# A change to a kernel

A Trainium2 kernel in raw Bass. Each change is traced through the code before it is run; then its result is given, and at the end why.

## The inputs

From the reference program:

~~~python
kernel_name = 'mk_macaron_d1_jaxref_r8_c68d62'
_drawn_inputs = setup_inputs
def setup_inputs(seed: int=0):
    np.random.seed(seed)
    _w = jnp.asarray
    def _L0_attn_setup():
        import jax, jax.numpy as jnp
        import numpy as np
        SHIFTS = (-32, -16, -4, -1, 1, 4, 16, 32)
        LN_EPS = 1e-05
        key = jax.random.key(seed)
        k_x, k_g, k_v, k_gm, k_bt = jax.random.split(key, 5)
        B, L, D = (4, 512, 128)
        n = len(SHIFTS) + 1
        scale = 1.0 / np.sqrt(D)
        x = jax.random.normal(k_x, (B, L, D), dtype=jnp.float32)
        gate_W = jax.random.normal(k_g, (n * D, D), dtype=jnp.float32) * scale
        value_W = jax.random.normal(k_v, (D, D), dtype=jnp.float32) * scale
        gamma = jnp.ones((D,), dtype=jnp.float32)
        beta = jnp.zeros((D,), dtype=jnp.float32)
        return {'x': x, 'gate_W': gate_W, 'value_W': value_W, 'gamma': gamma, 'beta': beta}
    _L0_attn_in = _L0_attn_setup()
    def _L0_ffn_setup():
        import jax, jax.numpy as jnp
        import numpy as np
        HIDDEN = 128
        NUM_EXPERTS = 8
        TOP_K = 2
        key = jax.random.key(seed)
        k_x, k_r, k_w1, k_w2 = jax.random.split(key, 4)
        x = jax.random.normal(k_x, (4, 256, HIDDEN), dtype=jnp.float32)
        router_w = jax.random.normal(k_r, (NUM_EXPERTS, HIDDEN), dtype=jnp.float32) * HIDDEN ** (-0.5)
        w1 = jax.random.normal(k_w1, (NUM_EXPERTS, HIDDEN, 2 * HIDDEN), dtype=jnp.float32) * HIDDEN ** (-0.5)
        w2 = jax.random.normal(k_w2, (NUM_EXPERTS, 2 * HIDDEN, HIDDEN), dtype=jnp.float32) * (2 * HIDDEN) ** (-0.5)
        return {'x': x, 'router_w': router_w, 'w1': w1, 'w2': w2}
    _L0_ffn_in = _L0_ffn_setup()
    _d = {'L0_attn_x': _L0_attn_in['x'], 'L0_attn_gate_W': _L0_attn_in['gate_W'], 'L0_attn_value_W': _L0_attn_in['value_W'], 'L0_attn_gamma': _L0_attn_in['gamma'], 'L0_attn_beta': _L0_attn_in['beta'], 'L0_ffn_router_w': _L0_ffn_in['router_w'], 'L0_ffn_w1': _L0_ffn_in['w1'], 'L0_ffn_w2': _L0_ffn_in['w2']}
    _x0 = _d['L0_attn_x']
    _d['L0_attn_x'] = jax.random.normal(jax.random.fold_in(jax.random.key(seed), 1), (4, 1024, 128), dtype=_x0.dtype)
    del _x0
    return _d
def setup_inputs(seed=0):
    import zlib
    import numpy as np
    out = dict(_drawn_inputs(seed))
    spreads = {'L0_attn_gamma': (1.0, 0.2), 'L0_attn_beta': (0.0, 0.1)}
    factors = {}
    for name, (base, spread) in spreads.items():
        noise = np.random.default_rng([zlib.crc32(name.encode()), seed]).standard_normal(out[name].shape)
        drawn = base * np.exp(spread * noise) if base else spread * noise
        out[name] = jnp.asarray(drawn.astype(out[name].dtype))
    for name, factor in factors.items():
        out[name] = (out[name] * factor).astype(out[name].dtype)
    return out
~~~

## The kernel

This version passes the check below. Parts that the changes do not touch are left out, as marked.

~~~python
from contextlib import ExitStack
import concourse.bass as bass
from concourse import mybir
F32 = mybir.dt.float32
I32 = mybir.dt.int32
U32 = mybir.dt.uint32
ALU = mybir.AluOpType
ACT = mybir.ActivationFunctionType
AX_X = mybir.AxisListType.X
P = 128
# ... lines 11 to 16 stand in the diff
    FH = FF // P
    NS = len(SHIFTS)
    U = NS + 1
    HALO = max(SHIFTS)
    TPS = SEQ // P
    HALF = SEQ // 2
    HT = TPS // 2
    TOPK = 2
    TILES = TOPK * TPS + E - 1
    PAIRS = (TILES + 1) // 2
    NSEG = 2 * BATCH
    NG = NSEG * PAIRS
    CHUNKS = 4
    CT = 2 * PAIRS // CHUNKS
    NU, NTB, NY, NTH = 3, 2, 4, 4
    GROUPS = 4
# ... lines 33 to 48 stand in the diff
        return 2 if pair % PAIRS < PAIRS - 1 or TILES % 2 == 0 else 1
    x_tiles = x_in.rearrange("b s d -> (b s) d").rearrange("(n p) d -> p n d", p=P)
    out_tiles = out.rearrange("b s d -> (b s) d").rearrange("(n p) d -> p n d", p=P)
    rows = TILES * P
    xs = [nc.dram_tensor(f"xs{k}", (rows, D), F32, kind="Internal").ap() for k in range(2)]
    ys = [nc.dram_tensor(f"ys{k}", (rows, D), F32, kind="Internal").ap() for k in range(2)]
    xs_tiles = [a.rearrange("(n p) d -> p n d", p=P) for a in xs]
    ys_tiles = [a.rearrange("(n p) d -> p n d", p=P) for a in ys]
    with ExitStack() as ctx:
        def sb(name, shape, dt=F32):
            return ctx.enter_context(nc.sbuf_tensor(name, shape, dt))
        def psum(name, shape):
            return ctx.enter_context(nc.psum_tensor(name, shape, F32))
        def sem(name):
            return ctx.enter_context(nc.semaphore(name))
# ... lines 64 to 66 left out
        mixT = sb("mixT", [P, U, P])
        rt_raw = sb("rt_raw", [E, D])
# ... lines 69 to 74 left out
        zeros = sb("zeros", [P, 4 * P])
# ... lines 76 to 79 left out
        xn = sb("xn", [P, 2, TPS, D])
        xnT = sb("xnT", [P, 2, HALF])
        xn2 = sb("xn2", [P, TPS, D])
        xm = sb("xm", [P, 2, HALF])
        xg = sb("xg", [P, 2, 2 * PAIRS, D])
# ... lines 85 to 87 left out
        y = sb("y", [P, NY, 2, D])
        g = sb("g", [P, TOPK, TPS, D])
        th = sb("th", [P, NTH, SEQ])
        prod = sb("prod", [P, 2, SEQ])
        acc = sb("acc", [P, SEQ])
        v_pad = sb("v_pad", [P, SEQ + 2 * HALO])
        o_mix = sb("o_mix", [P, TPS, D])
# ... lines 95 to 103 stand in the diff
        m_cnt = sb("m_cnt", [P, E, TPS])
        incl = sb("incl", [P, E, TPS])
        full = sb("full", [P, E, TPS])
        need = sb("need", [P, 3, E])
        place = sb("place", [P, E, TPS])
        where = sb("where", [P, TOPK, E, TPS])
        slot_f = sb("slot_f", [P, TOPK, TPS])
        slot = sb("slot", [P, RING, TOPK, TPS], U32)
        wk = sb("wk", [P, RING, TOPK, TPS])
        past = sb("past", [1, 2 * PAIRS, E])
        of_tile = sb("of_tile", [1, 2 * PAIRS])
        expert = sb("expert", [1, 2, 2 * PAIRS], I32)
        ps_u = psum("ps_u", [P, NU, 512])
        ps_h = psum("ps_h", [P, 2, FH, P])
        ps_d = psum("ps_d", [P, 512])
        ps_t = psum("ps_t", [P, NTB, 512])
        ps_r = psum("ps_r", [P, 512])
        logits = ps_r[:, 0:TPS * E].rearrange("p (j e) -> p j e", e=E)
        ranks = ps_r[:, 64:128].rearrange("p (e j) -> p e j", e=E)
# ... lines 123 to 129 stand in the diff
        s_hturn, s_hread = sem("h_turned"), sem("h_copied")
        s_down, s_yread = sem("down_done"), sem("y_copied")
        s_ystore = [sem(f"y_stored_{r}") for r in range(NY)]
        s_xg = [[sem(f"rows_in_{k}_{c}") for c in range(CHUNKS)] for k in range(2)]
        s_scat = [sem(f"rows_scattered_{k}") for k in range(2)]
        s_gath = [sem(f"rows_gathered_{k}") for k in range(GROUPS)]
        s_link = sem("dve_link")
        s_xn, s_lgt, s_gap, s_tanh = sem("xn_ready"), sem("logits_ready"), sem("gap_ready"), sem("tanh_ready")
# ... lines 138 to 216 stand in the diff
                sp.wait_ge(s_scat[n % 2], 16 * TOPK * TPS * (n // 2 + 1))
                if n >= 2:
                    sp.wait_ge(s_turned, turn_at["x", (n - 1) * PAIRS - 1] + 1)
                for c in range(CHUNKS):
                    w = slice(c * CT, min((c + 1) * CT, TILES))
                    sp.dma_start(xg[:, n % 2, w, :], xs_tiles[n % 2][:, w, :]).then_inc(s_xg[n % 2][c], 16)
            def store_y(G):
                n, q = divmod(G, PAIRS)
                if n >= 2 and q == 0:
                    for k in range(GROUPS):
                        sp.wait_ge(s_gath[k], 16 * TOPK * TG * (n - 1))
                sp.wait_ge(s_yread, G + 1)
                t = tiles_of(G)
                sp.dma_start(ys_tiles[n % 2][:, 2 * q:2 * q + t, :], y[:, G % NY, 0:t, :]).then_inc(s_ystore[G % NY], 16)
            def store_out(n):
                for k in range(GROUPS):
                    sp.wait_ge(s_comb, n * GROUPS + k + 1)
# ... lines 234 to 244 stand in the diff
            sp.wait_ge(s_out, 16 * GROUPS * BATCH)
        @block.tensor
        def _(pe):
            held = {}
            def turn_bank(key):
                n = turn_at[key]
# ... lines 251 to 253 left out
            def product_bank(key):
                n = product_at[key]
                if n >= NU:
                    pe.wait_ge(s_uread, n - NU + 1)
                return ps_u[:, n % NU, :]
            def turn_rows(G):
                n, q = divmod(G, PAIRS)
                pe.wait_ge(s_xg[n % 2][2 * q // CT], 16 * (n // 2 + 1))
                if q == 0:
                    pe.wait_ge(s_exp, n + 1)
                held[G] = [pe.value_load(expert[0:1, n % 2, 2 * q + t:2 * q + t + 1], min_val=0, max_val=E - 1)
                           for t in range(tiles_of(G))]
                bank = turn_bank(("x", G))
                for t in range(tiles_of(G)):
                    i = pe.transpose(bank[:, t * P:(t + 1) * P], xg[:, n % 2, 2 * q + t, :], ident[:])
                i.then_inc(s_turned, 1)
            def up(G):
                pe.wait_ge(s_tevac, turn_at["x", G] + 1)
                if G == 0:
                    pe.wait_ge(s_w, 16 * (1 + FH))
                bank = product_bank(("up", G))
                for t in range(tiles_of(G)):
                    i = pe.matmul(bank[:, t * FF:(t + 1) * FF], xT[:, G % 2, t * P:(t + 1) * P],
                                  wts[:, bass.ds(held[G][t], 1), 0:FF], start=True, stop=True)
                i.then_inc(s_u, 1)
            def turn_h(G):
                pe.wait_ge(s_uread, product_at["up", G] + 1)
# ... lines 281 to 286 left out
            def down(G):
# ... lines 288 to 297 left out
            def turn_norm(n):
                for k in range(2):
                    pe.wait_ge(s_xn, 2 * n + k + 1)
                    bank = turn_bank(("route", n, k))
                    for j in range(HT):
                        i = pe.transpose(bank[:, j * P:(j + 1) * P], xn[:, n % 2, k * HT + j, :], ident[:])
                    i.then_inc(s_turned, 1)
            def router(n):
                if n:
                    pe.wait_ge(s_slot, n)
                for k in range(2):
                    pe.wait_ge(s_tevac, turn_at["route", n, k] + 1)
                    for j in range(HT):
                        i = pe.matmul(logits[:, k * HT + j, :], xnT[:, k, j * P:(j + 1) * P], rtT[:], start=True, stop=True)
                i.then_inc(s_lgt, 1)
            def rank(n):
                pe.wait_ge(s_cnt, n + 1)
                m = m_cnt[:].rearrange("p e j -> p (e j)")
                pe.matmul(ranks, later[:], m, start=True, stop=True)
                pe.matmul(totals, ones[:], m, start=True, stop=True).then_inc(s_rank, 1)
            def turn_mix_weights(r):
                if r == 0:
                    pe.wait_ge(s_mixw, 32)
                bank = turn_bank(("mixw", r))
                for k, u in enumerate(MIXW_ROUNDS[r]):
                    i = pe.transpose(bank[:, k * P:(k + 1) * P], mix_raw[:, u, :], ident[:])
                i.then_inc(s_turned, 1)
            def turn_norm2(s):
                for k in range(2):
                    pe.wait_ge(s_xn2, 2 * s + k + 1)
                    bank = turn_bank(("norm2", s, k))
                    for j in range(HT):
                        i = pe.transpose(bank[:, j * P:(j + 1) * P], xn2[:, k * HT + j, :], ident[:])
                    i.then_inc(s_turned, 1)
            def mix_unit(s, i):
                u, k = divmod(i, 2)
                pe.wait_ge(s_tevac, turn_at["norm2", s, k] + 1)
                bank = product_bank(("mix", s, i))
                pe.matmul(bank, mixT[:, u, :], xm[:, k, :], start=True, stop=True).then_inc(s_u, 1)
            def turn_mixed(s):
                pe.wait_ge(s_mixed, s + 1)
                for k in range(2):
                    bank = turn_bank(("mixed", s, k))
                    for j in range(HT):
                        c = (k * HT + j) * P
                        i = pe.transpose(bank[:, j * P:(j + 1) * P], acc[:, c:c + P], ident[:])
                    i.then_inc(s_turned, 1)
# ... lines 345 to 379 stand in the diff
                act.wait_ge(s_turned, turn_at[key] + 1)
                act.activation(dst, bank, ACT.Copy).then_inc(s_tevac, 1)
            def bank_of(key):
                return ps_t[:, turn_at[key] % NTB, :]
            def copy_rows(G):
                key, w = ("x", G), tiles_of(G) * P
                if G >= 2:
                    act.wait_ge(s_u, product_at["up", G - 2] + 1)
                copy_turned(key, xT[:, G % 2, 0:w], bank_of(key)[:, 0:w])
            def gelu(G):
                n, w = product_at["up", G], tiles_of(G)
                act.wait_ge(s_u, n + 1)
                if G >= 2:
                    act.wait_ge(s_hturn, G - 1)
                act.activation(h[:, G % 2, 0:w, :], ps_u[:, n % NU, 0:w * FF], ACT.Gelu).then_inc(s_uread, 1)
            def copy_y(G):
                w = tiles_of(G)
                act.wait_ge(s_down, G + 1)
                if G >= NY:
                    act.wait_ge(s_ystore[G % NY], 16 * (G // NY))
                act.activation(y[:, G % NY, 0:w, :], ps_d[:, 0:w * D], ACT.Copy).then_inc(s_yread, 1)
            def copy_norm(n):
                for k in range(2):
                    if n and k == 0:
                        act.wait_ge(s_lgt, n)
                    copy_turned(("route", n, k), xnT[:, k, :], bank_of(("route", n, k)))
            def gap_tanh(n):
                act.wait_ge(s_gap, n + 1)
                act.activation(top[:, 5, :], top[:, 4, :], ACT.Tanh, scale=0.5).then_inc(s_tanh, 1)
            def copy_norm2(s):
                for k in range(2):
                    if s and k == 0:
                        act.wait_ge(s_u, product_at["mix", s - 1, 2 * U - 1] + 1)
                    copy_turned(("norm2", s, k), xm[:, k, :], bank_of(("norm2", s, k)))
            def copy_mixed(s):
                for k in range(2):
                    if s and k == 0:
                        act.wait_ge(s_omix, s)
                    copy_turned(("mixed", s, k), o_mix[:, k * HT:(k + 1) * HT, :], bank_of(("mixed", s, k)))
            def unit(s, i):
# ... lines 420 to 433 left out
                used = NS * s + u - 1 - NTH
                if used >= 0 and k == 0:
                    act.wait_ge(s_gate, used + 1)
# ... lines 437 to 469 stand in the diff
            def link(t):
                nonlocal links
                links += 1
                t.then_inc(s_link, 1)
                dve.wait_ge(s_link, links)
            def copy_h(G):
                w = tiles_of(G)
                dve.wait_ge(s_hturn, G + 1)
                if G >= 2:
                    dve.wait_ge(s_down, G - 1)
                dve.tensor_copy(hT[:, G % 2, 0:w, :, :], ps_h[:, 0:w, :, :]).then_inc(s_hread, 1)
            def norm_stats(w, src, eps):
                for j in range(TPS):
                    t = dve.bn_stats(stats[:, w, j, :], src[:, j, :])
                link(t)
# ... lines 485 to 493 stand in the diff
                    if j % HT == HT - 1:
                        t.then_inc(ready, 1)
            def norm(n):
                b = seq_of(n)
                if n < BATCH:
                    dve.wait_ge(s_x[b], 16)
# ... lines 500 to 506 stand in the diff
                v1, r1, v2, r2, gap = (top[:, k, :] for k in range(5))
                k1, lg2, k2 = (pick[:, k, :, :] for k in range(3))
                s1, s2 = (chosen[:, k, :, :].rearrange("p e j -> p j e") for k in range(TOPK))
                by_e = order[:].unsqueeze(1).broadcast_to([P, TPS, E])
                dve.wait_ge(s_lgt, n + 1)
                link(dve.tensor_reduce(v1, logits, AX_X, ALU.max))
                link(dve.tensor_tensor(k1, logits, spread_e(v1), ALU.is_equal))
                link(dve.tensor_tensor(k1, k1, by_e, ALU.mult))
                link(dve.tensor_reduce(r1, k1, AX_X, ALU.max))
                link(dve.tensor_tensor(s1, k1, spread_e(r1), ALU.is_equal))
                link(dve.scalar_tensor_tensor(lg2, s1, BELOW_ALL, logits, ALU.mult, ALU.add))
# ... lines 518 to 525 left out
                dve.tensor_tensor(m_cnt[:], chosen[:, 0, :, :], chosen[:, 1, :, :], ALU.add).then_inc(s_cnt, 1)
            def places(n):
# ... lines 528 to 531 left out
                last = incl[:, :, TPS - 1:TPS].broadcast_to([P, E, TPS])
                link(dve.tensor_tensor(full[:], last, bounds[:].unsqueeze(1).broadcast_to([P, E, TPS]), ALU.is_gt))
                link(dve.tensor_reduce(tiles_, full[:], AX_X, ALU.add))
                link(dve.tensor_tensor_scan(ends, ones[:, 0:E], tiles_, 0.0, ALU.mult, ALU.add))
                link(dve.tensor_tensor(rows_, ends, tiles_, ALU.subtract))
                link(dve.scalar_tensor_tensor(place[:], rows_.unsqueeze(2).broadcast_to([P, E, TPS]), float(P), incl[:],
                                              ALU.mult, ALU.add))
                link(dve.tensor_tensor(place[:], place[:], ranks, ALU.add))
                link(dve.tensor_tensor(where[:], chosen[:], place[:].unsqueeze(1).broadcast_to([P, TOPK, E, TPS]), ALU.mult))
                link(dve.tensor_reduce(slot_f[:], where[:].rearrange("p k e j -> p k j e"), AX_X, ALU.add))
                dve.tensor_copy(slot[:, n % RING, :, :], slot_f[:]).then_inc(s_slot, 1)
                link(dve.tensor_tensor(past[:], need[0:1, 2, :].unsqueeze(1).broadcast_to([1, 2 * PAIRS, E]),
                                       tile_no[:].unsqueeze(2).broadcast_to([1, 2 * PAIRS, E]), ALU.is_le))
                link(dve.tensor_reduce(of_tile[:], past[:], AX_X, ALU.add))
                if n >= 2:
                    dve.wait_ge(s_turned, turn_at["x", (n - 1) * PAIRS - 1] + 1)
                dve.tensor_scalar(expert[:, n % 2, :], of_tile[:], float(E - 1), None, ALU.min).then_inc(s_exp, 1)
                dve.wait_ge(s_tanh, n + 1)
                dve.tensor_scalar(wk[:, n % RING, 0, :], top[:, 5, :], 0.25, 0.25, ALU.mult, ALU.add)
                link(dve.tensor_scalar(wk[:, n % RING, 1, :], top[:, 5, :], -0.25, 0.25, ALU.mult, ALU.add))
            def combine(n, k):
                dve.wait_ge(s_gath[k], 16 * TOPK * TG * (n + 1))
                for a in range(TOPK):
                    for j in range(k * TG, (k + 1) * TG):
                        xt = x_res[:, seq_of(n) * TPS + j, :]
                        t = dve.scalar_tensor_tensor(xt, g[:, a, j, :], wk[:, n % RING, a, j:j + 1], xt, ALU.mult, ALU.add)
                    if a == 0:
                        link(t)
                t.then_inc(s_comb, 1)
            def norm2(s):
                dve.wait_ge(s_comb, GROUPS * (s + 1))
# ... lines 563 to 569 stand in the diff
                    dve.wait_ge(s_turned, turn_at["mixed", s - 1, 1] + 1)
                vs = v_pad[:, HALO + SHIFTS[u - 1]:HALO + SHIFTS[u - 1] + SEQ]
                t = th[:, (NS * s + u - 1) % NTH, :]
                to = acc[:] if u == 1 else prod[:, u % 2, :]
                dve.scalar_tensor_tensor(to, t, 1.0, vs, ALU.add, ALU.mult).then_inc(s_gate, 1)
                if u > 1:
                    dve.wait_ge(s_gate, NS * s + u)
                    t = dve.tensor_tensor(acc[:], acc[:], prod[:, u % 2, :], ALU.add)
                    if u < NS:
                        link(t)
                    else:
                        t.then_inc(s_mixed, 1)
            def out_stats(s):
                dve.wait_ge(s_tevac, turn_at["mixed", s, 1] + 1)
                norm_stats(2, o_mix, 4 * LN_EPS)
            def out_add(s):
                for j in range(TPS):
                    t = dve.scalar_tensor_tensor(z_mix[:, j, :], o_mix[:, j, :], mv[:, 2, j, 0:1], gamma_b[:],
                                                 ALU.subtract, ALU.mult)
# ... lines 589 to 595 stand in the diff
                t.then_inc(s_omix, 1)
                dve.wait_ge(s_omix, s + 1)
            dve.memset(zeros[:], 0.0).then_inc(s_zeros, 1)
            for e in range(E):
                dve.memset(order[:, e:e + 1], float(E - e))
                dve.memset(bounds[:, e:e + 1], float(P * e))
            for i in range(2 * PAIRS):
                dve.memset(tile_no[:, i:i + 1], float(i))
            dve.memset(carry[:, :, 1:], 1.0)
# ... lines 605 to 636 stand in the diff
        def _(pool):
# ... lines 638 to 644 stand in the diff
                for j in range(TPS):
                    for k in range(TOPK):
                        pool.indirect_dma_start(
                            out=xs[n % 2], out_offset=bass.IndirectOffsetOnAxis(ap=slot[:, n % RING, k, j:j + 1], axis=0),
                            in_=xn[:, n % 2, j, :], in_offset=None).then_inc(s_scat[n % 2], 16)
            def gather(n):
                for r in range(NY):
                    pool.wait_ge(s_ystore[r], 16 * (n + 1) * (PAIRS // NY))
                for c in range(GROUPS):
                    if n:
                        pool.wait_ge(s_comb, (n - 1) * GROUPS + c + 1)
                    for j in range(c * TG, (c + 1) * TG):
                        for k in range(TOPK):
                            pool.indirect_dma_start(
# ... lines 659 to 665 stand in the diff
            pool.affine_select(out=later[:], in_=later[:], compare_op=ALU.is_ge, fill=0.0,
# ... lines 667 to 691 stand in the diff
    import concourse.bacc as _bacc
    from concourse import mybir as _mybir
    from concourse.bass_utils import run_bass_kernel_spmd as _run
    nc = _bacc.Bacc("TRN2", target_bir_lowering=False, num_devices=1)
    arrays, args = {}, []
    for name in _INS:
        a = _np.ascontiguousarray(inputs[name])
        arrays[f"in_{name}_dram"] = a
        args.append(nc.dram_tensor(f"in_{name}_dram", a.shape, _mybir.dt.from_np(a.dtype), kind="ExternalInput").ap())
    shape = arrays["in_L0_attn_x_dram"].shape
    args.append(nc.dram_tensor("out_0_dram", shape, _mybir.dt.float32, kind="ExternalOutput").ap())
# ... lines 703 to 705 left out
~~~

## The check

Each version is built for the chip and then run in the instruction-level simulator with its race detector on. The run must end, and the outputs must be finite and agree with the reference within bounds. A version can fail by a data race, a semaphore race, a deadlock, NaN or inf, wrong values, a read of memory that it has not written, or a refusal by the build. The simulator fills memory that was never written with NaN and refuses most reads of bytes that still belong to an earlier tile.

## Change 1, to the kernel above

~~~diff
--- before.py
+++ after.py
@@ -11,6 +11,7 @@
 SHIFTS = (0, -32, -16, -4, -1, 1, 4, 16, 32)
 LN_EPS = 1e-05
 BELOW_ALL = -3.0e38
+GUESS = float(0x5F3759DF)
 def macaron_program(nc, x_in, gate_W, value_W, gamma, beta, router_w, w1, w2, out):
     BATCH, SEQ, D = x_in.shape
     E, _, FF = w1.shape
@@ -33,16 +34,37 @@
     TG = TPS // GROUPS
     RING = 4
     assert D == P and FH == 2 and TPS == E == 8 and PAIRS % CHUNKS == 0 and PAIRS % NY == 0
-    TURN_STEP, NORM2_STEP, TURN2_STEP, OSTAT_STEP, OADD_STEP = 0, 0, 1, 1, 2
-    UNITS_AT = {2: 3, 3: 3, 4: 3, 5: 3, 6: 2, 7: 2, 8: 2, 9: 2}
-    GATES_AT = {4: (1,), 5: (2,), 6: (3,), 7: (4,), 8: (5,), 9: (6, 7), 10: (8,), 11: (9,)}
-    COMBINE_AT = {7: (0, 1), 8: (2, 3)}
+    COMBINE_AT = {4: (0,), 5: (1,), 7: (2,), 8: (3,)}
+    NORM2_STEP, TURN2_STEP = 8, 9
+    UNITS_FIRST = {9: 2, 10: 2, 11: 4}
+    UNITS_THEN = {0: 2, 1: 2, 2: 2, 3: 2, 4: 2, 5: 2}
+    GATES_FIRST = {11: (1,)}
+    GATES_THEN = {0: (2,), 1: (3,), 2: (4,), 3: (5,), 4: (6,), 5: (7,), 6: (8,), 7: (9,)}
+    TURN_STEP, OSTAT_STEP, OADD_STEP = 8, 8, 9
     MIXW_ROUNDS = (range(0, 4), range(4, 8), range(8, U))
     MIXW_AT = {4: 0, 5: 1, 6: 2}
-    def route_step(n):
-        return 3 if n >= 3 else 0
-    def units_before(q):
-        return sum(c for s, c in UNITS_AT.items() if s < q)
+    ROUTE_AT = [{}, {}, {}, {}]
+    for n in range(2, NSEG):
+        for k in range(4):
+            ROUTE_AT[k][(n - 2, k) if n < BATCH else ((n - 2, 10), (n - 2, 11), (n - 1, 0), (n - 1, 2))[k]] = n
+    MOVES = [("to", 0), ("to", 1), ("to", 2), ("from", 0), ("to", 3), ("from", 1)]
+    for n in range(BATCH, NSEG):
+        MOVES += [("from", n - 2), ("to", n)]
+    MOVES += [("from", NSEG - 2), ("from", NSEG - 1)]
+    def units_at(n, q):
+        if 0 <= n - 2 < BATCH and q in UNITS_THEN:
+            before = sum(UNITS_FIRST.values()) + sum(c for k, c in UNITS_THEN.items() if k < q)
+            return n - 2, range(before, before + UNITS_THEN[q])
+        if 0 <= n - 1 < BATCH and q in UNITS_FIRST:
+            before = sum(c for k, c in UNITS_FIRST.items() if k < q)
+            return n - 1, range(before, before + UNITS_FIRST[q])
+        return 0, range(0)
+    def gates_at(n, q):
+        if 0 <= n - 2 < BATCH and q in GATES_THEN:
+            return n - 2, GATES_THEN[q]
+        if 0 <= n - 1 < BATCH and q in GATES_FIRST:
+            return n - 1, GATES_FIRST[q]
+        return 0, ()
     def seq_of(n):
         return n % BATCH
     def tiles_of(pair):
@@ -95,9 +117,9 @@
         z_mix = sb("z_mix", [P, TPS, D])
         stats = sb("stats", [P, 3, TPS, 6])
         mv = sb("mv", [P, 3, TPS, 2])
-        veps = sb("veps", [P, 3, TPS])
+        veps = sb("veps", [P, TPS])
+        newton = sb("newton", [P, 2, TPS])
         rstd = sb("rstd", [P, 3, TPS])
-        m_half = sb("m_half", [P, TPS])
         top = sb("top", [P, 6, TPS])
         pick = sb("pick", [P, 3, TPS, E])
         chosen = sb("chosen", [P, TOPK, E, TPS])
@@ -123,7 +145,7 @@
         totals = ps_r[:, 128:192]
         s_x = [sem(f"x_in_{b}") for b in range(BATCH)]
         s_w, s_rt, s_mixw, s_gb = (sem(f"{k}_in") for k in ("weights", "router", "mix_weights", "gamma_beta"))
-        s_zeros, s_xs0 = sem("zeros_ready"), sem("xs_cleared")
+        s_zeros, s_xs0 = sem("zeros_ready"), [sem(f"xs_cleared_{k}") for k in range(2)]
         s_clear, s_ident, s_const = sem("consts_cleared"), sem("ident_ready"), sem("dve_consts_ready")
         s_turned, s_tevac = sem("turned"), sem("turned_copied")
         s_u, s_uread = sem("product_ready"), sem("product_read")
@@ -138,79 +160,60 @@
         s_cnt, s_rank, s_slot, s_exp = sem("choice_ready"), sem("ranks_ready"), sem("slots_ready"), sem("experts_ready")
         s_comb, s_xn2 = sem("combined"), sem("xn2_ready")
         s_gate, s_mixed, s_omix = sem("gate_used"), sem("mixed_ready"), sem("mix_added")
-        s_var, s_rstd = [sem(f"var_ready_{w}") for w in range(3)], [sem(f"rstd_ready_{w}") for w in range(3)]
         s_out = sem("out_stored")
         def x_seq(b):
             return x_res[:, b * TPS:(b + 1) * TPS, :]
         def turn_uses():
-            at, n = {}, 0
-            def use(key):
-                nonlocal n
-                at[key] = n
-                n += 1
-            use(("router", 0))
-            for k in range(2):
-                use(("route", 0, k))
-            for G in range(-2, NG + 2):
-                if 0 <= G + 2 < NG:
-                    use(("x", G + 2))
-                if G < 0:
-                    continue
-                n_, q = divmod(G, PAIRS)
-                for key in side_turns(n_, q):
-                    use(key)
-            return at
-        def side_turns(n, q):
-            if n == 0 and q in MIXW_AT:
-                yield ("mixw", MIXW_AT[q])
-            if q == TURN_STEP and 0 <= n - 3 < BATCH:
-                yield ("mixed", n - 3, 0)
-                yield ("mixed", n - 3, 1)
-            if q == TURN2_STEP and 0 <= n - 2 < BATCH:
-                yield ("norm2", n - 2, 0)
-                yield ("norm2", n - 2, 1)
-            if n + 1 < NSEG and q == route_step(n) + 1:
-                yield ("route", n + 1, 0)
-                yield ("route", n + 1, 1)
+            keys = [("router", 0)] + [("route", n, k) for n in range(2) for k in range(2)]
+            for n in range(NSEG):
+                keys += [("x", n * PAIRS), ("x", n * PAIRS + 1)]
+                for q in range(PAIRS):
+                    if q + 2 < PAIRS:
+                        keys.append(("x", n * PAIRS + q + 2))
+                    if n == 0 and q in MIXW_AT:
+                        keys.append(("mixw", MIXW_AT[q]))
+                    if q == TURN_STEP and 0 <= n - 2 < BATCH:
+                        keys += [("mixed", n - 2, 0), ("mixed", n - 2, 1)]
+                    if q == TURN2_STEP and 0 <= n - 1 < BATCH:
+                        keys += [("norm2", n - 1, 0), ("norm2", n - 1, 1)]
+                    if (n, q) in ROUTE_AT[1]:
+                        keys += [("route", ROUTE_AT[1][n, q], k) for k in range(2)]
+            return {key: i for i, key in enumerate(keys)}
         def product_uses():
-            at, n = {}, 0
-            for G in range(-2, NG + 2):
-                if 0 <= G + 1 < NG:
-                    at["up", G + 1] = n
-                    n += 1
-                if G < 0:
-                    continue
-                n_, q = divmod(G, PAIRS)
-                for i in side_units(n_, q):
-                    at["mix", n_ - 2, i] = n
-                    n += 1
-            return at
-        def side_units(n, q):
-            if 0 <= n - 2 < BATCH:
-                return range(units_before(q), units_before(q) + UNITS_AT.get(q, 0))
-            return range(0)
+            keys = []
+            for n in range(NSEG):
+                keys.append(("up", n * PAIRS))
+                for q in range(PAIRS):
+                    if q + 1 < PAIRS:
+                        keys.append(("up", n * PAIRS + q + 1))
+                    s, units = units_at(n, q)
+                    keys += [("mix", s, i) for i in units]
+            return {key: i for i, key in enumerate(keys)}
         turn_at, product_at = turn_uses(), product_uses()
-        assert units_before(PAIRS) == 2 * U
+        assert sum(k[0] == "mix" for k in product_at) == 2 * U * BATCH
         block = ctx.enter_context(nc.Block())
         @block.sync
         def _(sp):
-            sp.dma_start(x_seq(0), x_tiles[:, 0:TPS, :]).then_inc(s_x[0], 16)
-            sp.dma_start(rt_raw[:], router_w).then_inc(s_rt, 16)
-            sp.wait_ge(s_zeros, 1)
-            for k in range(2):
+            def clear(k):
                 for c in range(0, TILES, 4):
                     w = min(4, TILES - c)
                     sp.dma_start(xs_tiles[k][:, c:c + w, :],
-                                 zeros[:, 0:w * D].rearrange("p (n d) -> p n d", d=D)).then_inc(s_xs0, 16)
+                                 zeros[:, 0:w * D].rearrange("p (n d) -> p n d", d=D)).then_inc(s_xs0[k], 16)
+            for b in range(2):
+                sp.dma_start(x_seq(b), x_tiles[:, b * TPS:(b + 1) * TPS, :]).then_inc(s_x[b], 16)
+                if b == 0:
+                    sp.dma_start(rt_raw[:], router_w).then_inc(s_rt, 16)
+            sp.wait_ge(s_zeros, 1)
+            clear(0)
             sp.dma_start(wts[:, :, 0:FF], w1.rearrange("e d f -> d e f")).then_inc(s_w, 16)
             for k in range(FH):
                 sp.dma_start(wts[:, :, FF + k * D:FF + (k + 1) * D],
                              w2.rearrange("e (k p) d -> p k e d", p=P)[:, k, :, :]).then_inc(s_w, 16)
-            sp.dma_start(x_seq(1), x_tiles[:, TPS:2 * TPS, :]).then_inc(s_x[1], 16)
+            clear(1)
+            for b in range(2, BATCH):
+                sp.dma_start(x_seq(b), x_tiles[:, b * TPS:(b + 1) * TPS, :]).then_inc(s_x[b], 16)
             sp.dma_start(mix_raw[:, 0:1, :], value_W.rearrange("(u e) d -> e u d", e=P)).then_inc(s_mixw, 16)
             sp.dma_start(mix_raw[:, 1:U, :], gate_W.rearrange("(u e) d -> e u d", e=P)).then_inc(s_mixw, 16)
-            for b in range(2, BATCH):
-                sp.dma_start(x_seq(b), x_tiles[:, b * TPS:(b + 1) * TPS, :]).then_inc(s_x[b], 16)
             sp.dma_start(gamma_b[:], gamma.rearrange("(a d) -> a d", a=1).partition_broadcast(P)).then_inc(s_gb, 16)
             sp.dma_start(beta_b[:], beta.rearrange("(a d) -> a d", a=1).partition_broadcast(P)).then_inc(s_gb, 16)
             def load_rows(n):
@@ -234,11 +237,12 @@
                     w = slice(seq_of(n) * TPS + k * TG, seq_of(n) * TPS + (k + 1) * TG)
                     sp.dma_start(out_tiles[:, w, :], x_res[:, w, :]).then_inc(s_out, 16)
             load_rows(0)
+            load_rows(1)
             for n in range(NSEG):
                 for q in range(PAIRS):
-                    if q == 8 and n + 1 < NSEG:
-                        load_rows(n + 1)
                     store_y(n * PAIRS + q)
+                if n + 1 < NSEG and n > 0:
+                    load_rows(n + 1)
                 if n - 1 >= BATCH:
                     store_out(n - 1)
             store_out(NSEG - 1)
@@ -345,35 +349,39 @@
             pe.wait_ge(s_ident, 1)
             pe.wait_ge(s_rt, 16)
             pe.transpose(turn_bank(("router", 0))[:, 0:E], rt_raw[:], ident[0:E, 0:E]).then_inc(s_turned, 1)
-            turn_norm(0)
-            router(0)
-            rank(0)
-            for G in range(-2, NG + 2):
-                if 0 <= G + 1 < NG:
-                    up(G + 1)
-                if 0 <= G < NG:
+            for n in range(2):
+                turn_norm(n)
+                router(n)
+                rank(n)
+            for n in range(NSEG):
+                first = n * PAIRS
+                turn_rows(first)
+                turn_rows(first + 1)
+                up(first)
+                for q in range(PAIRS):
+                    G = first + q
+                    if q + 1 < PAIRS:
+                        up(G + 1)
                     turn_h(G)
-                if 0 <= G - 1 < NG:
-                    down(G - 1)
-                if 0 <= G + 2 < NG:
-                    turn_rows(G + 2)
-                if G < 0:
-                    continue
-                n, q = divmod(G, PAIRS)
-                s = n - 2
-                if n == 0 and q in MIXW_AT:
-                    turn_mix_weights(MIXW_AT[q])
-                if q == TURN_STEP and 0 <= n - 3 < BATCH:
-                    turn_mixed(n - 3)
-                if q == TURN2_STEP and 0 <= s < BATCH:
-                    turn_norm2(s)
-                if n + 1 < NSEG and q == route_step(n) + 1:
-                    turn_norm(n + 1)
-                    router(n + 1)
-                for i in side_units(n, q):
-                    mix_unit(s, i)
-                if n + 1 < NSEG and q == route_step(n) + 3:
-                    rank(n + 1)
+                    if q:
+                        down(G - 1)
+                    if q + 2 < PAIRS:
+                        turn_rows(G + 2)
+                    if n == 0 and q in MIXW_AT:
+                        turn_mix_weights(MIXW_AT[q])
+                    if q == TURN_STEP and 0 <= n - 2 < BATCH:
+                        turn_mixed(n - 2)
+                    if q == TURN2_STEP and 0 <= n - 1 < BATCH:
+                        turn_norm2(n - 1)
+                    if (n, q) in ROUTE_AT[1]:
+                        turn_norm(ROUTE_AT[1][n, q])
+                        router(ROUTE_AT[1][n, q])
+                    s, units = units_at(n, q)
+                    for i in units:
+                        mix_unit(s, i)
+                    if (n, q) in ROUTE_AT[3]:
+                        rank(ROUTE_AT[3][n, q])
+                down(first + PAIRS - 1)
         @block.scalar
         def _(act):
             def copy_turned(key, dst, bank):
@@ -437,33 +445,38 @@
                 act.activation(th[:, (NS * s + u - 1) % NTH, k * HALF:(k + 1) * HALF], bank, ACT.Tanh,
                                scale=0.5).then_inc(s_uread, 1)
             copy_turned(("router", 0), rtT[:], bank_of(("router", 0))[:, 0:E])
-            copy_norm(0)
-            gap_tanh(0)
-            for G in range(-2, NG + 2):
-                if 0 <= G + 1 < NG:
-                    gelu(G + 1)
-                if 0 <= G - 1 < NG:
-                    copy_y(G - 1)
-                if 0 <= G + 2 < NG:
-                    copy_rows(G + 2)
-                if G < 0:
-                    continue
-                n, q = divmod(G, PAIRS)
-                s = n - 2
-                if n == 0 and q in MIXW_AT:
-                    us = MIXW_ROUNDS[MIXW_AT[q]]
-                    key = ("mixw", MIXW_AT[q])
-                    copy_turned(key, mixT[:, us[0]:us[-1] + 1, :], bank_of(key)[:, 0:len(us) * P])
-                if q == TURN_STEP and 0 <= n - 3 < BATCH:
-                    copy_mixed(n - 3)
-                if q == TURN2_STEP and 0 <= s < BATCH:
-                    copy_norm2(s)
-                if n + 1 < NSEG and q == route_step(n) + 1:
-                    copy_norm(n + 1)
-                for i in side_units(n, q):
-                    unit(s, i)
-                if n + 1 < NSEG and q == route_step(n) + 3:
-                    gap_tanh(n + 1)
+            for n in range(2):
+                copy_norm(n)
+                gap_tanh(n)
+            for n in range(NSEG):
+                first = n * PAIRS
+                copy_rows(first)
+                copy_rows(first + 1)
+                gelu(first)
+                for q in range(PAIRS):
+                    G = first + q
+                    if q + 1 < PAIRS:
+                        gelu(G + 1)
+                    if q:
+                        copy_y(G - 1)
+                    if q + 2 < PAIRS:
+                        copy_rows(G + 2)
+                    if n == 0 and q in MIXW_AT:
+                        us = MIXW_ROUNDS[MIXW_AT[q]]
+                        key = ("mixw", MIXW_AT[q])
+                        copy_turned(key, mixT[:, us[0]:us[-1] + 1, :], bank_of(key)[:, 0:len(us) * P])
+                    if q == TURN_STEP and 0 <= n - 2 < BATCH:
+                        copy_mixed(n - 2)
+                    if q == TURN2_STEP and 0 <= n - 1 < BATCH:
+                        copy_norm2(n - 1)
+                    if (n, q) in ROUTE_AT[1]:
+                        copy_norm(ROUTE_AT[1][n, q])
+                    s, units = units_at(n, q)
+                    for i in units:
+                        unit(s, i)
+                    if (n, q) in ROUTE_AT[3]:
+                        gap_tanh(ROUTE_AT[3][n, q])
+                copy_y(first + PAIRS - 1)
         @block.vector
         def _(dve):
             links = 0
@@ -485,9 +498,17 @@
                 for j in range(TPS):
                     t = dve.bn_aggr(mv[:, w, j, :], stats[:, w, j, :])
                 link(t)
-                dve.tensor_scalar(veps[:, w, :], mv[:, w, :, 1], eps, None, ALU.add).then_inc(s_var[w], 1)
-            def norm_apply(w, turn, src, dst, ready):
-                dve.wait_ge(s_rstd[w], turn + 1)
+                inv_std(w, eps)
+            def inv_std(w, eps):
+                r, sq = rstd[:, w, :], newton[:, 0, :]
+                dve.tensor_scalar(newton[:, 1, :], mv[:, w, :, 1], -0.5, -0.5 * eps, ALU.mult, ALU.add)
+                link(dve.tensor_scalar(veps[:], mv[:, w, :, 1], eps, None, ALU.add))
+                link(dve.tensor_scalar(r.bitcast(I32), veps[:].bitcast(I32), -0.5, GUESS, ALU.mult, ALU.add))
+                for _ in range(4):
+                    link(dve.tensor_tensor(sq, r, r, ALU.mult))
+                    link(dve.tensor_tensor(sq, sq, newton[:, 1, :], ALU.mult))
+                    link(dve.scalar_tensor_tensor(r, sq, 1.5, r, ALU.add, ALU.mult))
+            def norm_apply(w, src, dst, ready):
                 for j in range(TPS):
                     t = dve.tensor_scalar(dst[:, j, :], src[:, j, :], mv[:, w, j, 0:1], rstd[:, w, j:j + 1],
                                           ALU.subtract, ALU.mult)
@@ -500,7 +521,7 @@
                 norm_stats(0, x_seq(b), LN_EPS)
                 if n >= 2:
                     dve.wait_ge(s_scat[n % 2], 16 * TOPK * TPS * (n // 2))
-                norm_apply(0, n, x_seq(b), xn[:, n % 2, :, :], s_xn)
+                norm_apply(0, x_seq(b), xn[:, n % 2, :, :], s_xn)
             def spread_e(ap):
                 return ap.unsqueeze(2).broadcast_to([P, TPS, E])
             def choose(n):
@@ -563,7 +584,7 @@
                 norm_stats(1, x_seq(s), LN_EPS)
                 if s:
                     dve.wait_ge(s_turned, turn_at["norm2", s - 1, 1] + 1)
-                norm_apply(1, s, x_seq(s), xn2[:], s_xn2)
+                norm_apply(1, x_seq(s), xn2[:], s_xn2)
             def gate(s, u):
                 dve.wait_ge(s_uread, product_at["mix", s, 2 * u + 1] + 1)
                 if u == 1 and s:
@@ -589,7 +610,6 @@
                 if s == 0:
                     dve.wait_ge(s_gb, 32)
                 link(dve.tensor_tensor(x_seq(s), x_seq(s), beta_b[:].unsqueeze(1).broadcast_to([P, TPS, D]), ALU.add))
-                dve.wait_ge(s_rstd[2], s + 1)
                 for j in range(TPS):
                     xt = x_res[:, s * TPS + j, :]
                     t = dve.scalar_tensor_tensor(xt, z_mix[:, j, :], rstd[:, 2, j:j + 1], xt, ALU.mult, ALU.add)
@@ -605,32 +625,31 @@
             dve.memset(carry[:, :, 0:1], 0.0)
             dve.memset(ones[:], 1.0).then_inc(s_const, 1)
             dve.wait_ge(s_const, 1)
-            norm(0)
-            choose(0)
-            places(0)
-            for G in range(NG + 1):
-                if G < NG:
-                    copy_h(G)
-                n, q = divmod(G, PAIRS)
-                s = n - 2
-                if q == NORM2_STEP and 0 <= s < BATCH:
-                    norm2(s)
-                if q == OSTAT_STEP and 0 <= n - 3 < BATCH:
-                    out_stats(n - 3)
-                if q == OADD_STEP and 0 <= n - 3 < BATCH:
-                    out_add(n - 3)
-                if n + 1 < NSEG and q == route_step(n):
-                    norm(n + 1)
-                if n + 1 < NSEG and q == route_step(n) + 2:
-                    choose(n + 1)
-                if n + 1 < NSEG and q == route_step(n) + 3:
-                    places(n + 1)
-                if 0 <= s < BATCH:
-                    for u in GATES_AT.get(q, ()):
+            for n in range(2):
+                norm(n)
+                choose(n)
+                places(n)
+            for n in range(NSEG):
+                for q in range(PAIRS):
+                    copy_h(n * PAIRS + q)
+                    if 0 < n and q in COMBINE_AT:
+                        for k in COMBINE_AT[q]:
+                            combine(n - 1, k)
+                    s, gates = gates_at(n, q)
+                    for u in gates:
                         gate(s, u)
-                if 0 < n < NSEG:
-                    for k in COMBINE_AT.get(q, ()):
-                        combine(n - 1, k)
+                    if q == NORM2_STEP and 0 <= n - 1 < BATCH:
+                        norm2(n - 1)
+                    if q == OSTAT_STEP and 0 <= n - 2 < BATCH:
+                        out_stats(n - 2)
+                    if q == OADD_STEP and 0 <= n - 2 < BATCH:
+                        out_add(n - 2)
+                    if (n, q) in ROUTE_AT[0]:
+                        norm(ROUTE_AT[0][n, q])
+                    if (n, q) in ROUTE_AT[2]:
+                        choose(ROUTE_AT[2][n, q])
+                    if (n, q) in ROUTE_AT[3]:
+                        places(ROUTE_AT[3][n, q])
             for k in range(GROUPS):
                 combine(NSEG - 1, k)
         @block.gpsimd
@@ -638,7 +657,7 @@
             def scatter(n):
                 pool.wait_ge(s_slot, n + 1)
                 if n < 2:
-                    pool.wait_ge(s_xs0, 16 * 2 * -(-TILES // 4))
+                    pool.wait_ge(s_xs0[n], 16 * -(-TILES // 4))
                 else:
                     for c in range(CHUNKS):
                         pool.wait_ge(s_xg[n % 2][c], 16 * (n // 2))
@@ -659,7 +678,6 @@
                                 out=g[:, k, j, :], out_offset=None, in_=ys[n % 2],
                                 in_offset=bass.IndirectOffsetOnAxis(ap=slot[:, n % RING, k, j:j + 1], axis=0),
                             ).then_inc(s_gath[c], 16)
-            pool.memset(m_half[:], -0.5)
             pool.memset(ident[:], 0.0)
             pool.memset(later[:], -1.0).then_inc(s_clear, 1)
             pool.wait_ge(s_clear, 1)
@@ -667,25 +685,11 @@
                                base=0, pattern=[[-1, P]], channel_multiplier=1)
             pool.affine_select(out=ident[:], in_=ident[:], compare_op=ALU.not_equal, fill=1.0,
                                base=0, pattern=[[-1, P]], channel_multiplier=1).then_inc(s_ident, 1)
-            def inv_std(w, turn):
-                pool.wait_ge(s_var[w], turn + 1)
-                pool.tensor_tensor(rstd[:, w, :], veps[:, w, :], m_half[:], ALU.pow).then_inc(s_rstd[w], 1)
-            inv_std(0, 0)
-            scatter(0)
-            for n in range(NSEG):
-                if 0 <= n - 2 < BATCH:
-                    inv_std(1, n - 2)
-                if 0 <= n - 3 < BATCH:
-                    inv_std(2, n - 3)
-                if n + 1 < NSEG and route_step(n) == 0:
-                    inv_std(0, n + 1)
-                if n:
-                    gather(n - 1)
-                if n + 1 < NSEG:
-                    if route_step(n):
-                        inv_std(0, n + 1)
-                    scatter(n + 1)
-            gather(NSEG - 1)
+            for way, n in MOVES:
+                if way == "to":
+                    scatter(n)
+                else:
+                    gather(n)
 _INS = ['L0_attn_x', 'L0_attn_gate_W', 'L0_attn_value_W', 'L0_attn_gamma', 'L0_attn_beta', 'L0_ffn_router_w', 'L0_ffn_w1', 'L0_ffn_w2']
 def kernel(**inputs):
     import numpy as _np
~~~

### Trace

1. The diff, hunk by hunk.
 - Constants: `GUESS` is added.
 - Schedule tables: `ROUTE_AT`, `MOVES`, `units_at` and `gates_at` replace `route_step` and `units_before`.
 - SBUF: `veps` shrinks to `[P, TPS]`, `newton` `[P, 2, TPS]` is added, `m_half` goes.
 - Semaphores: `s_xs0` becomes two; `s_var` and `s_rstd` go.
 - `turn_uses` and `product_uses` are rewritten over segments.
 - SP: load order, `clear(k)`, `load_rows(1)` early, later loads at segment ends.
 - PE and ACT: two sequences are routed in a preamble, and the pair pipeline is drained per segment.
 - DVE: `inv_std` by Newton steps, `norm_apply` without its wait, new main loop with early routing.
 - Pool: scatter wait per buffer, `MOVES` order, no `pow`.

2. Sizes. TPS = 8, TILES = 23, PAIRS = 12, NSEG = 8, CT = 6. `ROUTE_AT` places n = 2 at (0,0), (0,1), (0,2), (0,3) and n = 3 at (1,0) to (1,3). n = 4 goes at (2,10), (2,11), (3,0), (3,2), and n = 7 at (5,10), (5,11), (6,0), (6,2). SBUF growth is 64 bytes for `newton`, less 64 for `veps` and 32 for `m_half`, so no space question arises.

3. Is `inv_std` sound? It writes `newton[:, 1, :]` with no link, then a linked `veps`. The Vector queue is strict FIFO, but an order of issue alone does not make a read safe. The next reader of `newton[:, 1, :]` comes three linked operations later, and each `link` waits for a completion on that same engine. The int32 view of `veps` times -0.5 plus 1597463007 is computed in fp32 and stored as int32, a rounding of about 128 units in the bit pattern, harmless to a first guess. Four steps of r(1.5 - 0.5·v·r²) converge. The operands are all fp32 or int32 in SBUF, partition 0 onward. Every later reader of `rstd` follows `link`, which replaces the removed `s_rstd` waits.

4. Clearing of `xs`. `clear(k)` issues DMAs at c = 0, 4, 8, 12, 16, 20, which is six, so 96 on `s_xs0[k]`. `scatter(n)` for n < 2 waits for `16 * -(-23 // 4)` = 96. The totals agree.

5. The preamble. PE does `turn_norm(0)`, `router(0)`, `rank(0)`, then the same for 1. `router(1)` waits `s_slot >= 1`, given by `places(0)` on DVE, after its reads of `ranks`. ACT runs `copy_norm(0)`, `gap_tanh(0)`, `copy_norm(1)`, with `s_lgt >= 1` before `xnT` is overwritten. `places(0)` and `places(1)` skip the `n >= 2` wait. DVE passes to the main loop.

6. Turn keys, numbered: router 0; routes of n = 0, 1 take 1 to 4; x0 = 5, x1 = 6. At q = 0 comes x2 = 7. At q = 1 come x3 = 8 and the route of n = 2 at 9 and 10. Then x4 = 11 at q = 2, x5 = 12 at q = 3, x6 = 13 and mixw 14 at q = 4, x7 = 15 and mixw 16 at q = 5, x8 = 17 and mixw 18 at q = 6, x9 = 19, x10 = 20, and x11 = 21 at q = 9. PE and ACT emit in this order, so the indices agree.

7. DVE in segment 0. At (0,0): `copy_h(0)`, `norm(2)`, which waits `s_scat[0] >= 16 * TOPK * TPS * 1` = 256, met by `scatter(0)`, first in `MOVES`. PE turns those rows at (0,1). `choose(2)` at (0,2) waits `s_lgt >= 3`, met by PE at (0,1). `places(2)` comes at (0,3), after `copy_h(3)`. PE reaches `rank(2)` at (0,3), so its ranks arrive.

8. Does the rest of `places(2)` fit its earlier position? It still contains:
 `if n >= 2:` / `dve.wait_ge(s_turned, turn_at["x", (n - 1) * PAIRS - 1] + 1)`.
 With n = 2 the pair is 11, its turn index 21, so the wait is `s_turned >= 22`. It guards `expert[:, n % 2, :]`, whose half 0 PE's `turn_rows` still reads by `value_load` for segment 0. Pair 11 is turned by `turn_rows(G + 2)` at G = 9.

9. Can PE reach G = 9 while DVE stands in step 3? DVE has issued `copy_h(0)` to `copy_h(3)`, so `s_hread` is at most 4. `copy_h` is the only writer of `hT`, and `s_hread` is its signal. The waits on `s_hread` lie in left-out lines of `turn_h` and `down`. Their exact form is not visible, but `copy_h` evacuates the single buffer `ps_h`, which `turn_h` refills, and `hT` feeds `down`. A `down(4)` run without `copy_h(4)` would multiply pair 2's old values in `hT`. The passing kernel therefore needs that dependence.

10. With that dependence, PE can finish step 4, where `down(3)` uses `copy_h(3)`. At step 5 it needs `copy_h(4)`, for `turn_h(5)` or at the latest for `down(4)`. Both precede `turn_rows(7)` in the PE stream. `s_turned` has then counted indices 0 to 14, so its value is 15, against 22 wanted. No other engine increments `s_turned`.

11. Could some other increment or order free it? ACT only consumes turned banks. SP and Pool touch neither semaphore. DVE runs in order, so `copy_h(4)` cannot pass the blocked wait. The cycle is: DVE `places(2)` waits for PE's pair 11; PE waits for DVE's `copy_h(4)`. In the version before, `places(2)` stood at segment 1 step 3, after pair 11, so the same line was already satisfiable.

12. The remaining places, briefly. `places(3)` at (1,3) waits for pair 23, the last of segment 1, turned at (1,9), and would block the same way. `places(4)` at (3,2) waits for pair 35, in segment 2, already turned. The layout of `MOVES` closes: "to 2" precedes "from 0", and `gather(0)` needs only segment 0's stores before `combine(0, 0)` at (1,4). `load_rows(2)` comes after segment 1's stores, before PE's segment 2. `norm(4)` at (2,10) follows `out_add(0)` at (2,9).

13. Ranking. Before the block no unordered access shows: `xn[:, 0]` is guarded by the scatter wait, `xnT` by `s_lgt`, `ps_r` by `s_slot`. The circular wait in the first segment does not depend on timing, so it is met on every schedule. The forecast is a deadlock at `places(2)`; the exact wording of the `s_hread` waits stays unseen.

Verdict before the run: it deadlocks (chance of passing: 3 in 100).

### Result

The version deadlocked.

~~~text
DeadlockException: Deadlock detected!
simulate(): machine quiescent with 16 timeline(s) still parked — deadlock:
  Core 0: PE waits for DVE, DVE waits for PE.
  Core 0: PE is stuck at I-874 (Matmult, kernel.py:289): h_copied (Sem119) is 4 and must be >= 5. DVE I-9328 (TensorCopy, kernel.py:493) would add 1, but comes 4 instructions after I-9321, where DVE is stuck; 91 more instructions would add to it.
  Core 0: DVE is stuck at I-9321 (TensorScalarPtr, kernel.py:569): turned (Sem114) is 15 and must be >= 22. PE I-929 (Matmult, kernel.py:272) would add 1, but comes 20 instructions after I-874, where PE is stuck; 116 more instructions would add to it.
  Core 0: PL is stuck at I-11182 (EventSemaphore, just before kernel.py:677): y_stored_0 (Sem1
~~~

## Trying a fix

Steps 8 to 11 found it: DVE I-9321 is the `expert` write of `places(2)`, at `turned` 15 of 22; PE I-874 lacks the fifth `h_copied`. The two-deep `expert` cannot hold segments 0 to 2, so a repair needs `RING` depth and its matching wait.

~~~diff
--- before.py
+++ after.py
@@ -135,5 +135,5 @@
         past = sb("past", [1, 2 * PAIRS, E])
         of_tile = sb("of_tile", [1, 2 * PAIRS])
-        expert = sb("expert", [1, 2, 2 * PAIRS], I32)
+        expert = sb("expert", [1, RING, 2 * PAIRS], I32)
         ps_u = psum("ps_u", [P, NU, 512])
         ps_h = psum("ps_h", [P, 2, FH, P])
@@ -266,5 +266,5 @@
                 if q == 0:
                     pe.wait_ge(s_exp, n + 1)
-                held[G] = [pe.value_load(expert[0:1, n % 2, 2 * q + t:2 * q + t + 1], min_val=0, max_val=E - 1)
+                held[G] = [pe.value_load(expert[0:1, n % RING, 2 * q + t:2 * q + t + 1], min_val=0, max_val=E - 1)
                            for t in range(tiles_of(G))]
                 bank = turn_bank(("x", G))
@@ -565,7 +565,7 @@
                                        tile_no[:].unsqueeze(2).broadcast_to([1, 2 * PAIRS, E]), ALU.is_le))
                 link(dve.tensor_reduce(of_tile[:], past[:], AX_X, ALU.add))
-                if n >= 2:
-                    dve.wait_ge(s_turned, turn_at["x", (n - 1) * PAIRS - 1] + 1)
-                dve.tensor_scalar(expert[:, n % 2, :], of_tile[:], float(E - 1), None, ALU.min).then_inc(s_exp, 1)
+                if n >= RING:
+                    dve.wait_ge(s_turned, turn_at["x", (n - RING + 1) * PAIRS - 1] + 1)
+                dve.tensor_scalar(expert[:, n % RING, :], of_tile[:], float(E - 1), None, ALU.min).then_inc(s_exp, 1)
                 dve.wait_ge(s_tanh, n + 1)
                 dve.tensor_scalar(wk[:, n % RING, 0, :], top[:, 5, :], 0.25, 0.25, ALU.mult, ALU.add)
~~~

`places(2)` and `places(3)` now write unused slots and need no turn. `places(4)` at (3,2) waits only for pair 11, the last reader of slot 0, turned in segment 0; later sequences keep that distance. `expert` grows by 192 bytes. The gather, scatter, gate and row-load orders close when walked forward. Remaining risk lies in left-out waits and in errors after the deadlock point, such as the Newton guess. Chance of passing: 88 in 100.

The patched version passed the check.

The run confirms that the deadlock is gone under the simulator; the patched version was not run on a chip. The patch cures the fault: early routing stays, at a cost of 192 bytes of `expert`, and reuse is still guarded. "A repair needs `RING` depth" is too strong: by the code, three slots with a wait for segment n - 3 would also close the cycle. The new wait was not tested alone.

## Why change 1 failed

The deciding rule comes from the code and the message: two in-order streams each wait for a later instruction of the other. Before the change, `places(2)` stood at segment 1, step 3, after segment 0's last turn, so its reuse wait was already met. The Trainium skill's page on debugging hangs names unsatisfiable semaphore waits as a cause of hangs, so a chip would hang too (not run).

The trace in hindsight. The forecast was right, by the real cause. Steps 8 to 10 decided it, and their 22, 15 and 4 all recount and match the message.

Step 11 is false in "SP and Pool touch neither semaphore": `load_rows` on SP waits on `s_turned` for n >= 2. SP only waits there, so the cycle stands.

Steps 9 and 10 rested on left-out lines for the `s_hread` wait. The message settles that it exists and wants 5. Counting on from the transpose in `turn_rows` that the message places at line 272, the stuck line 289 falls in `turn_h`, so it is the first of step 10's two candidates.

Step 12's second block, `places(3)` waiting for pair 23, is real by the code but was never reached in the failing run. The patched version does not have it, since n = 3 is below `RING`.

To carry over. When a change moves a block of work earlier in an engine's stream, re-evaluate every wait inside it, reuse waits included, at the new position, and check that the other engine can reach the awaited count without any instruction that stands behind that wait.
